# A change to a kernel

A Trainium2 kernel in raw Bass. Each change is traced through the code before it is run; then its result is given, and at the end why.

## The inputs

From the reference program:

~~~python
kernel_name = 'mk_xattn_seq_d4_seqx_r8_132c3b'
~~~

The reference program's inputs, by name, type and shape:

~~~text
x: float32 [16, 56, 256]
ctx_1024: float32 [16, 1500, 128]
pos_1xS: int32 [1, 56]
mask_BxS_ik0: int32 [16, 56]
mask_BxS2_bk0: bool [16, 1500]
L0_xattn_ln_in_w: float32 [256]
L0_xattn_ln_post_attn_w: float32 [256]
L0_xattn_ln_post_cross_w: float32 [256]
L0_xattn_v_qkv: float32 [256, 768]
L0_xattn_l_qkv: float32 [256, 768]
L0_xattn_v_dense: float32 [256, 256]
L0_xattn_l_dense: float32 [256, 256]
L0_xattn_cq_w: float32 [256, 128]
L0_xattn_ckv_w: float32 [128, 256]
L0_xattn_cdense_w: float32 [128, 256]
L0_xattn_v_gate: float32 [256, 688]
L0_xattn_v_up: float32 [256, 688]
L0_xattn_v_down: float32 [688, 256]
L0_xattn_l_gate: float32 [256, 688]
L0_xattn_l_up: float32 [256, 688]
L0_xattn_l_down: float32 [688, 256]
L1_xattn_W_mem: float32 [256, 128]
L1_xattn_W_gate: float32 [256, 512]
L1_xattn_b_gate: float32 [256]
L1_xattn_norm_w: float32 [256]
L2_xattn_ln_q_g: float32 [256]
L2_xattn_ln_q_b: float32 [256]
L2_xattn_Wq: float32 [256, 1024]
L2_xattn_Wkv: float32 [128, 2048]
L2_xattn_Wo: float32 [1024, 256]
L2_xattn_attn_gate: float32 [1]
L2_xattn_ln_ff_g: float32 [256]
L2_xattn_ln_ff_b: float32 [256]
L2_xattn_W1: float32 [256, 1024]
L2_xattn_W2: float32 [1024, 256]
L2_xattn_ff_gate: float32 [1]
L3_xattn_ln_q_g: float32 [256]
L3_xattn_ln_q_b: float32 [256]
L3_xattn_Wq: float32 [256, 1024]
L3_xattn_Wkv: float32 [128, 2048]
L3_xattn_Wo: float32 [1024, 256]
L3_xattn_attn_gate: float32 [1]
L3_xattn_ln_ff_g: float32 [256]
L3_xattn_ln_ff_b: float32 [256]
L3_xattn_W1: float32 [256, 1024]
L3_xattn_W2: float32 [1024, 256]
L3_xattn_ff_gate: float32 [1]
~~~

## The kernel

This version passes the check below. Parts that the changes do not touch are left out, as marked.

~~~python
from contextlib import ExitStack
import numpy as np
import concourse.bass as bass
from concourse import mybir
F32 = mybir.dt.float32
BF16 = mybir.dt.bfloat16
F16 = mybir.dt.float16
I32 = mybir.dt.int32
U8 = mybir.dt.uint8
ALU = mybir.AluOpType
ACT = mybir.ActivationFunctionType
AX_X = mybir.AxisListType.X
P = 128
B, S, D = 16, 56, 256
T = B * S
HT = T // 2
HB = B // 2
KD = D // P
# ... lines 19 to 22 left out
TK = CK // KT
HEADS = 16
# ... lines 25 to 34 left out
QG = 4
GR = P // QG
GC = HEADS // QG * S
# ... lines 38 to 41 left out
SHIFT = UP * UP
STACKED = 16 * 3 * QG
QP = 64
VECTORS = ["L0_xattn_ln_in_w", "L0_xattn_ln_post_cross_w", "L0_xattn_ln_post_attn_w", "L1_xattn_b_gate",
           "L1_xattn_norm_w"] + [f"L{n}_xattn_{v}" for n in (2, 3) for v in ("ln_q_g", "ln_q_b", "ln_ff_g", "ln_ff_b")]
# ... lines 47 to 51 left out
def constants():
    ident = np.eye(P, dtype=np.float32)
    mean = np.full((P, P), 1.0 / D, np.float32)
# ... lines 55 to 80 left out
    parts = {"ident": ident, "mean": mean, "turn": turn, "causal": causal, "head16": head16, "quad": quad,
# ... lines 82 to 145 left out
def half(h):
    return slice(h * HT, (h + 1) * HT)
def build(nc, a, out):
    ctx = ExitStack()
    with ctx:
# ... lines 151 to 153 left out
        def sem(name):
            if name not in sems:
                sems[name] = ctx.enter_context(nc.semaphore(name))
            return sems[name]
# ... lines 158 to 161 left out
        bank = [psum[:, i, :] for i in range(8)]
        const = sb("const", [P, nconst])
        K = {n: const[:, s:e] for n, (s, e) in where.items()}
        ident, mean = K["ident"], K["mean"]
# ... lines 166 to 168 left out
        X = sb("X", [P, KD, T])
        XN = sb("XN", [P, KD, T])
        XA = sb("XA", [P, KD, T])
        XB = sb("XB", [P, KD, T])
        std = sb("std", [P, T])
# ... lines 174 to 221 left out
        z_sum = [XN[:, k, :] for k in range(2)]
        z_qh = pe_q[0][:, 0:T // 2].bitcast(F16)
        z_ql = pe_q[0][:, T // 2:T].bitcast(F16)
        z_dh, z_dl = (t[:, :, :].rearrange("p k t -> p (k t)").bitcast(F16)
                      .rearrange("p (b h s) -> p b h s", b=B, h=4) for t in (XB, XN))
# ... lines 227 to 232 left out
        y_diag_all = XN[:, 1, :].bitcast(BF16)
        y_diag = [y_diag_all[:, p * QH:(p + 1) * QH] for p in range(2)]
        y_wide = XN[:, 0, 0:QH]
# ... lines 236 to 256 left out
        z_raw = XA[:, 0, 0:2 * GC].rearrange("p (x h s) -> p x h s", x=2, h=4)
        z_half = XA[:, 0, 2 * GC:3 * GC].rearrange("p (x h s) -> p x h s", x=2, h=2)
        z_few = XA[:, 0, 3 * GC:3 * GC + 2 * S].rearrange("p (x s) -> p x s", x=2)
# ... lines 260 to 283 left out
        def vector(name, k, l=None):
            return vec[:, VECTORS.index(name), k:k + 1]
# ... lines 286 to 288 left out
        def wait_alone(eng, name, value):
            eng.wait_ge(sem(name), value)
            eng.sem_inc(sem("waits_alone"), 1)
# ... lines 292 to 296 left out
        def emptied(eng, tag):
            n, bk, engine, count, old = ev.at[tag]
            eng.wait_ge(sem("emptied_" + engine), count)
        def take(eng, tag):
            n, bk, engine, count, old = ev.at[tag]
            eng.wait_ge(sem("acc_ready"), n + 1)
            return bank[bk]
# ... lines 304 to 326 left out
            with eng.If(n > 1):
                with eng.Fori(1, n) as i:
                    tail(b, p, base + i - 1, i - 1)
                    first(b, p, base + i, i, word)
                    main(b, p, base + i, i, word)
            between()
            tail(b, p, base + n - 1, n - 1)
            return base + n
        def over_walks(eng, N, begin, attend):
            begin(0, 0)
            attend(0, 0, False, True)
            with eng.Fori(0, N // 2 - 1) as i:
                attend(2 * i + 1, 1, True, True)
                attend(2 * i + 2, 0, True, True)
            attend(N - 1, 1, True, False)
        def ahead(b, t):
            if b == 0 and t < 2:
                at = (2 * t + 2, 2 * t + 3)
            else:
                at = (4 + t,)
            return [(b + 1 + k // UNITS, k % UNITS) for k in at if b + 1 + k // UNITS < B]
# ... lines 348 to 353 stand in the diff
        SUMS = NT - 3
        ADDED = NT - SUMS
        KR = 3 * GR + QG
        SLOTS = 4
        HALF = HEADS * S // 2
        PARTS = 2 * KT
        EXTRA = 49
        def over_batches(eng, step):
            with eng.Fori(0, B // SLOTS - 1) as i:
                for s in range(SLOTS):
                    step(SLOTS * i + s, s, True, True, True, True)
            for s in range(SLOTS):
                step(B - SLOTS + s, s, s < 3, s < 2, s < 1, True)
        def chunk_word(eng, b):
            word = entry(eng, T_WORD + b, 2 ** (W_FIRST + 2) - 1, 1)
            n = (word & (2 * CHUNKS - 1)).with_bounds(min_val=1, max_val=CHUNKS)
            before = (word >> W_MORE) & (2 ** (W_FIRST - W_MORE) - 1)
            return n, before, (word >> W_FIRST) & (CHUNKS - 1)
        def walks(eng, more, step):
            with eng.If(more < 1):
                for b in range(B):
# ... lines 375 to 388 left out
        def _(sp):
# ... lines 390 to 395 left out
            load(const[:, :], a["const"], "const_in")
            load(vec[:, :, :], a["vectors"], "const_in")
            load(gates[:, :], a["gates"], "const_in")
            load(X[:, :, :], a["xT"].rearrange("(k p) t -> p k t", p=P), "x_in")
# ... lines 400 to 469 left out
            for l in range(2):
# ... lines 471 to 476 left out
                if l == 0:
                    sp.wait_ge(sem("block_done"), 1)
# ... lines 479 to 498 left out
            for h in range(2):
                emptied(sp, ("ff2", 1, h, KD - 1))
                sp.dma_start(dst[:, :, half(h)], X[:, :, half(h)]).then_inc(sem("out_done"), 16)
            sp.wait_ge(sem("out_done"), 32)
        @block.gpsimd
        def _(pool):
# ... lines 505 to 518 left out
            def stage_tokens(i, p):
                pool.wait_ge(sem("sa_vT"), i + 1)
                for bb in range(2):
                    t0 = i * PR + bb * S
                    for m in range(2):
                        last = nc.gpsimd.tensor_tensor(
# ... lines 525 to 527 left out
                last.then_inc(sem("sa_staged"), 1)
# ... lines 529 to 653 left out
        def _(act):
            for x, c in CFG.items():
                act.sem_inc(sem(x + "_expd"), 2)
                act.sem_inc(sem(x + "_pT"), 2)
                act.sem_inc(sem(x + "_rows"), 2 * c["rounds"])
            act.sem_inc(sem("x2_expd"), 3)
            act.sem_inc(sem("x2_out"), 2)
            act.sem_inc(sem("sa_out"), 1)
            act.sem_inc(sem("m_rows"), 1)
            act.wait_ge(sem("const_in"), 48)
            nc.scalar.activation(gates[:, :], gates[:, :], ACT.Tanh).then_inc(sem("gates_ready"), 1)
# ... lines 665 to 670 left out
            def roots(tag, eps):
                for h in range(2):
                    act.wait_ge(sem(tag + "_var"), h + 1)
                    nc.scalar.activation(std[:, half(h)], bank[6 + h][:, 0:HT], ACT.Sqrt,
                                         bias=eps[:, :]).then_inc(sem(tag + "_std"), 1)
            def square(tag, l, h):
                act.wait_ge(sem(tag + "_centred"), 2 * l + h + 1)
                nc.scalar.activation(XB[:, :, half(h)], XN[:, :, half(h)], ACT.Square).then_inc(sem(tag + "_sq"), 1)
            def root(tag, l, h):
                act.wait_ge(sem(tag + "_var"), 2 * l + h + 1)
                nc.scalar.activation(std[:, half(h)], bank[5 + 2 * h][:, 0:HT], ACT.Sqrt, bias=eps5[:, :])\
# ... lines 682 to 685 left out
            def high_query(h, head, l):
                src = take(act, ("qk", l, h, head))
                nc.scalar.activation(y_q[:, HB * h:HB * (h + 1), 0, head * S:(head + 1) * S],
                                     src[:, 0:HT].rearrange("p (b s) -> p b s", b=HB), ACT.Copy, scale=UP)\
                    .then_inc(sem("q_high"), 1)
            squares("n1", lambda e, h: e.wait_ge(sem("x_in"), 16), X)
            roots("n1", eps6)
            act.sem_inc(sem("sa_pT"), 1)
            def sa_stage(i, p):
# ... lines 695 to 697 left out
                for d in range(2):
                    last = nc.scalar.activation(s_v[p][:, :, :, d, 0:S].rearrange("p b m s -> p m b s"), tokens(4),
                                                ACT.Copy)
                last.then_inc(sem("sa_staged_qv"), 1)
            def sa_exps(i, p):
                act.wait_ge(sem("sa_shifted"), i + 1)
                nc.scalar.activation(s_p[p], s_p[p], ACT.Exp, scale=float(HD0) ** -0.5).then_inc(sem("sa_exp"), 1)
            def sa_turned(i, p):
                act.wait_ge(sem("sa_turned"), i + 1 + 2)
                act.wait_ge(sem("sa_ctx"), i + 1)
                for j in range(2):
                    last = nc.scalar.activation(s_pT[p][:, 4 * j:4 * j + 4, :],
                                                bank[3 + j][:, :].rearrange("p (r q) -> p r q", r=4), ACT.Copy)
                last.then_inc(sem("sa_pT"), 1)
            def sa_attended(i):
                act.wait_ge(sem("sa_ctx"), i + 1 + 2)
                dst = XN[:, :, bass.ds(i * PR, PR)].rearrange("p m (b q) -> p m b q", b=2)
                nc.scalar.activation(dst, bank[5][:, 0:4 * S].rearrange("p (b m q) -> p m b q", b=2, m=2), ACT.Copy)\
                    .then_inc(sem("sa_out"), 1)
            def sa_turn(i, p, first=False, last=False, behind=True):
                if behind:
                    sa_stage(i + 2, p)
                if not last:
# ... lines 721 to 736 left out
            sa_turn(HB - 1, 1, last=True, behind=False)
            sa_attended(HB - 1)
            squares("n2", lambda e, h: emptied(e, ("dense0", h, 1)), X)
            roots("n2", eps6)
            act.sem_inc(sem("z_probs"), 2)
            def shifts(b):
                act.wait_ge(sem("z_turned"), b + 1)
                turned = bank[7][3 * GR:KR, 0:GC].rearrange("p (g n) -> p g n", g=1).to_broadcast([QG, QG, GC])
                nc.scalar.activation(QS[3 * GR:KR, :, b, :], turned, ACT.Copy, scale=1.0 / SHIFT)\
                    .then_inc(sem("z_shifts"), 1)
            def high_keys(b, c, bk=7):
# ... lines 748 to 751 left out
                nc.scalar.activation(z_kh[b % 2][:, c * PC:(c + 1) * PC], bank[bk][:, 0:PC], ACT.Copy, scale=UP)\
                    .then_inc(sem("z_kh"), 1)
            def values(b, c, bk=7):
# ... lines 755 to 757 left out
                nc.scalar.activation(z_v[b % 2][0:TK, 4 * c:4 * c + 4, :],
                                     bank[bk][0:TK, :].rearrange("p (t c) -> p t c", t=4), ACT.Copy)\
                    .then_inc(sem("z_values"), 1)
            def exps(b, t):
# ... lines 762 to 772 left out
                nc.scalar.activation(z_p[t % 4][0:TK, :].rearrange("p (k n) -> p k n", k=2), psum[0:TK, s:s + 2, 0:2 * GC],
                                     ACT.Exp, scale=float(CHD0) ** -0.5 / (UP * UP)).then_inc(sem("z_probs"), 1)
            def evacuate(b):
# ... lines 776 to 778 left out
                nc.scalar.activation(z_raw.rearrange("p x h s -> p (x h s)"), bank[6][:, 0:2 * GC], ACT.Copy)\
# ... lines 780 to 784 left out
            for h in range(4):
                last = nc.scalar.activation(z_dh[:, :, h, :], XA[:, 0, :].rearrange("p (b s) -> p b s", b=B), ACT.Copy,
                                            scale=K["quad"][:, h:h + 1])
            last.then_inc(sem("z_high"), 1)
# ... lines 789 to 874 left out
            squares("n3", lambda e, h: emptied(e, ("cdense", h, 1)), X)
            roots("n3", eps6)
            for h in range(2):
                for m in range(MT):
                    emptied(act, ("gate", h, m))
                    g = XN[0:P if m < MT - 1 else MR, m % 2, half(h)]
                    nc.scalar.activation(g, g, ACT.Silu).then_inc(sem("silu"), 1)
            for h in range(2):
                copy(("q1", h), XA[:, 0, half(h)], scale=float(D) ** -0.5)
# ... lines 884 to 887 left out
            for h in range(2):
                for m in range(KD):
                    copy(("mgate", h, m), XN[:, m, half(h)], func=ACT.Sigmoid, bias=vector("L1_xattn_b_gate", m))
            squares("n4", lambda e, h: e.wait_ge(sem("fused"), h + 1), XN)
            roots("n4", eps6)
# ... lines 893 to 905 left out
            square("nq", 0, 0)
            root("nq", 0, 0)
            for l in range(2):
                queries(l, 0, {0: lambda: square("nq", l, 1), 2: lambda: root("nq", l, 1)})
                queries(l, 1, {})
                def exps(u, b, c):
                    t, g = u // 2, u % 2
                    nc.scalar.activation(y_pT[t][0:TK, g * HALF:(g + 1) * HALF], bank[2 + u % 3][0:TK, 0:HALF], ACT.Exp,
                                         bias=y_bias[0:TK, bass.ds(b * NT + c * KT + t, 1)], scale=1.0 / SHIFT)\
                        .then_inc(sem("x2_expd"), 1)
                following = [None]
                def step(b, s, nxt, nxt2, nxt3, several):
# ... lines 918 to 926 left out
                    def extra(x, i):
                        c = entry(act, T_LIST + i * B + b, CHUNKS - 1)
                        extra_step(act, x, 22)
                        nc.scalar.activation(y_alpha[0:PR, :], y_step[0:PR, :], ACT.Exp, scale=1.0 / SHIFT)\
                            .then_inc(sem("x2_extra"), 1)
                        for u in range(PARTS):
                            extra_step(act, x, 29 + 3 * u)
                            t, g = u // 2, u % 2
                            nc.scalar.activation(y_pT[t][0:TK, g * HALF:(g + 1) * HALF], bank[2 + u % 3][0:TK, 0:HALF],
                                                 ACT.Exp, bias=y_bias[0:TK, bass.ds(b * NT + c * KT + t, 1)],
                                                 scale=1.0 / SHIFT).then_inc(sem("x2_extra"), 1)
# ... lines 938 to 949 left out
                hidden(l, 1, {2: lambda: square("nq", 1, 0), 3: lambda: root("nq", 1, 0)} if l == 0 else {})
        @block.vector
        def _(dve):
            for x in CFG:
                dve.sem_inc(sem(x + "_added"), 4)
            dve.sem_inc(sem("x2_rowmax"), 2)
            dve.sem_inc(sem("x2_den"), 1)
            dve.sem_inc(sem("x2_dsum"), 2)
            V = nc.vector
            step = [0, 0]
            def then(ins):
                step[1] += 1
                ins.then_inc(sem("dve_step"), 1)
                dve.wait_ge(sem("dve_step"), step[0] + step[1])
# ... lines 964 to 969 left out
            then(V.tensor_scalar(is1, ints, 1.0, None, ALU.is_equal))
            is1v, vmv = is1.rearrange("p (b s) -> p b s", b=B), vm[:, :].rearrange("p (b s) -> p b s", b=B)
            V.tensor_tensor(vmv[:, :, 0:S - 1], is1v[:, :, 0:S - 1], is1v[:, :, 1:S], ALU.mult)
            then(V.memset(vmv[:, :, S - 1:S], 0.0))
            def weigh(tag, w):
                for h in range(2):
                    for k in range(KD):
                        last = V.tensor_scalar(XN[:, k, half(h)], X[:, k, half(h)], vector(w, k), None, ALU.mult)
                    last.then_inc(sem(tag + "_ready"), 1)
            def inverse_roots(tag):
                for h in range(2):
                    dve.wait_ge(sem(tag + "_std"), h + 1)
                    then(V.reciprocal(std[:, half(h)], std[:, half(h)]))
            def normalise(tag, src, dst, w):
                for h in range(2):
                    dve.wait_ge(sem(tag + "_std"), h + 1)
                    then(V.reciprocal(std[:, half(h)], std[:, half(h)]))
                    for k in range(KD):
                        last = V.scalar_tensor_tensor(dst[:, k, half(h)], src[:, k, half(h)], vector(w, k),
                                                      std[:, half(h)], ALU.mult, ALU.mult)
                    last.then_inc(sem(tag + "_ready"), 1)
            def by_expert(tag, h):
                for k in range(KD):
                    last = V.tensor_tensor(XA[:, k, half(h)], XN[:, k, half(h)], vm[:, half(h)], ALU.mult)
                then(last)
                for k in range(KD):
                    last = V.tensor_tensor(XB[:, k, half(h)], XN[:, k, half(h)], XA[:, k, half(h)], ALU.subtract)
                last.then_inc(sem(tag), 1)
            def add_to_x(tag, m, h, gate=None):
                src = take(dve, tag)
                if gate is None:
                    inc_empty(V.tensor_tensor(X[:, m, half(h)], X[:, m, half(h)], src[:, 0:HT], ALU.add))
                else:
                    inc_empty(V.scalar_tensor_tensor(X[:, m, half(h)], src[:, 0:HT], gate, X[:, m, half(h)],
# ... lines 1004 to 1010 left out
            def leave(h, m):
                src = take(dve, ("qkv", h, m))
                inc_empty(V.tensor_tensor(qkv[:, m, half(h)], src[:, 0:HT], std[:, half(h)], ALU.mult))
# ... lines 1014 to 1016 left out
            then(V.tensor_scalar(posf[0:S, :], posi[0:S, :], float(S - 1), 0.0, ALU.min, ALU.max))
# ... lines 1018 to 1021 left out
            then(V.tensor_copy(maskf[0:B, :], masku[0:B, :]))
            any4, any1, none, go, place, many = (small[0:B, 0:4], small[0:B, 4:5], small[0:B, 5:6], small[0:B, 6:10],
                                                 small[0:B, 10:14], small[0:B, 14:15])
            then(V.tensor_reduce(any4, maskf[0:B, :].rearrange("p (c k) -> p c k", c=CHUNKS), AX_X, ALU.max))
            then(V.tensor_reduce(any1, any4, AX_X, ALU.max))
            then(V.tensor_scalar(none, any1, -1.0, 1.0, ALU.mult, ALU.add))
            then(V.tensor_scalar(go, any4, none, None, ALU.max))
            then(V.tensor_reduce(many, go, AX_X, ALU.add))
            V.memset(small[ONE_AT:ONE_AT + 1, 14:15], 1.0)
            for c in range(1, CHUNKS):
                then(V.tensor_tensor(place[:, c:c + 1], place[:, c - 1:c], go[:, c - 1:c], ALU.add))
            for m in range(4, 3 * KD):
                leave(0, m)
            for j in range(CHUNKS):
                is_j, numbered = small[0:B, 20:24], small[0:B, 24:28]
                then(V.tensor_scalar(is_j, place, float(j), None, ALU.is_equal))
                then(V.tensor_tensor(is_j, is_j, go, ALU.mult))
                for c in range(CHUNKS):
                    last = V.tensor_scalar(numbered[:, c:c + 1], is_j[:, c:c + 1], float(c), None, ALU.mult)
                then(last)
                then(V.tensor_reduce(small[0:B, 16 + j:17 + j], numbered, AX_X, ALU.add))
            then(V.tensor_scalar(maskf[0:B, :], maskf[0:B, :], -1.0, BIG, ALU.add, ALU.mult))
            V.tensor_scalar(biasb[0:B, :], maskf[0:B, :], any1, None, ALU.mult)
            then(V.tensor_scalar(small[:, 30:31], small[:, 4:5], D * float(HDX) ** -0.5, None, ALU.mult))
# ... lines 1046 to 1048 left out
            for m in range(3 * KD):
                leave(1, m)
                if m == SETUP_AT:
# ... lines 1052 to 1057 left out
                    then(V.tensor_copy(masktf[0:TK, :], masktu[0:TK, :]))
                    then(V.tensor_scalar(masktf[0:TK, :], masktf[0:TK, :], -1.0, BIG / 0.125, ALU.add, ALU.mult))
                    then(V.tensor_tensor(y_bias[0:TK, :].rearrange("p (b t) -> p b t", b=B),
# ... lines 1061 to 1065 left out
            for h in range(2):
                for m in range(2 * KD):
                    src = take(dve, ("turn", h, m))
                    V.tensor_tensor(by_seq(XN[:, m % 2, half(h)]), by_seq(src[:, 0:HT]), bs(sinT), ALU.mult)
                    then(V.tensor_tensor(by_seq(qkv[:, m, half(h)]), by_seq(qkv[:, m, half(h)]), bs(cosT), ALU.mult))
                    inc_empty(V.tensor_tensor(qkv[:, m, half(h)], qkv[:, m, half(h)], XN[:, m % 2, half(h)], ALU.add))
            dve.sem_inc(sem("sa_masked"), 1)
            dve.sem_inc(sem("sa_vbd"), 1)
# ... lines 1074 to 1076 left out
            def sa_shift(i, p, count):
                dve.wait_ge(sem("sa_scores"), i + 1)
                dve.wait_ge(sem("sa_turned"), i + 1)
                for m in range(2):
                    last = V.tensor_tensor(s_p[p][:, 8 * m:8 * m + 8, :],
# ... lines 1082 to 1084 left out
                last.then_inc(sem("sa_masked"), 1)
                dve.wait_ge(sem("sa_masked"), i + 2)
                V.tensor_reduce(s_mx, s_p[p], AX_X, ALU.max).then_inc(sem("dve_step"), 1)
                dve.wait_ge(sem("dve_step"), count + 1)
# ... lines 1089 to 1091 left out
                for j in range(2):
                    src = bank[2][QP * j:QP * j + QP, :].rearrange("p (b r i d) -> p b r i d", b=2, r=PAIRS, i=2)
                    last = V.tensor_copy(s_vbd[p][QP * j:QP * j + QP, :, :, HD0 * j:HD0 * j + HD0], src[:, :, :, j, :])
                last.then_inc(sem("sa_vbd"), 1)
            def sa_divide(i, p, count):
                dve.wait_ge(sem("sa_exp"), i + 1)
                V.tensor_reduce(s_sum, s_p[p], AX_X, ALU.add).then_inc(sem("dve_step"), 1)
                dve.wait_ge(sem("dve_step"), count + 1)
                V.reciprocal(s_inv, s_sum).then_inc(sem("dve_step"), 1)
                dve.wait_ge(sem("dve_step"), count + 2)
# ... lines 1102 to 1121 left out
            for h in range(2):
                src = take(dve, ("cq", h))
                inc_empty(V.scalar_tensor_tensor(XA[:, 0, half(h)], src[:, 0:HT], UP, std[:, half(h)],
                                                 ALU.mult, ALU.mult))
            def low_keys(b, c, bk=7):
# ... lines 1127 to 1130 left out
                V.scalar_tensor_tensor(z_kl[b % 2][:, at], bank[bk][:, 0:PC], UP, z_kh[b % 2][:, at],
# ... lines 1132 to 1145 left out
            def invert(b):
                dve.wait_ge(sem("z_one_each"), b + 1)
                V.reciprocal(z_few[:, 1, :], z_few[:, 1, :]).then_inc(sem("z_inverted"), 1)
            for h in range(2):
                emptied(dve, ("cq", h))
            then(V.tensor_copy(z_qh, XA[:, 0, :]))
            then(V.tensor_tensor(z_ql, XA[:, 0, :], z_qh, ALU.subtract))
            for h in range(4):
                last = V.tensor_scalar(z_dl[:, :, h, :], z_ql.rearrange("p (b s) -> p b s", b=B),
                                       K["quad"][:, h:h + 1], None, ALU.mult)
            last.then_inc(sem("z_low"), 1)
# ... lines 1157 to 1179 left out
            def attention(x, l, total):
# ... lines 1181 to 1224 left out
                def attend(b, p, before, behind):
# ... lines 1226 to 1228 left out
                    V.reciprocal(rl[p][0:M, 0:n], lsum[p][0:M, 0:n]).then_inc(sem(x + "_inverse"), 1)
# ... lines 1230 to 1239 left out
            then(V.tensor_tensor(std_v, std[:, :], vm[:, :], ALU.mult))
            then(V.tensor_tensor(std_l, std[:, :], std_v, ALU.subtract))
            for h in range(2):
                for m in range(MT):
                    r = P if m < MT - 1 else MR
                    g = XN[0:r, m % 2, half(h)]
                    src = take(dve, ("gate", h, m))
                    inc_empty(V.tensor_tensor(g, src[0:r, 0:HT], std[0:r, half(h)], ALU.mult))
                    src = take(dve, ("up", h, m))
                    dve.wait_ge(sem("silu"), MT * h + m + 1)
                    then(V.tensor_tensor(g, g, src[0:r, 0:HT], ALU.mult))
                    V.tensor_tensor(hv[0:r, m, half(h)], g, std_v[0:r, half(h)], ALU.mult)
                    inc_empty(V.tensor_tensor(hl[0:r, m, half(h)], g, std_l[0:r, half(h)], ALU.mult))
            for h in range(2):
                for m in range(KD):
                    add_to_x(("down", h, m), m, h)
            attention("x1", 0, None)
            for h in range(2):
                for m in range(KD):
                    emptied(dve, ("mgate", h, m))
                    then(V.tensor_tensor(XN[:, m, half(h)], XN[:, m, half(h)], XA[:, m, half(h)], ALU.mult))
# ... lines 1261 to 1270 stand in the diff
                dve.wait_ge(sem(tag + "_mean"), 2 * l + h + 1)
                for k in range(KD):
                    last = V.tensor_tensor(XN[:, k, half(h)], X[:, k, half(h)], bank[4 + 2 * h][:, 0:HT], ALU.subtract)
                last.then_inc(sem(tag + "_centred"), 1)
            def inverse_root(tag, l, h, part):
                dve.wait_ge(sem(tag + "_std"), 2 * l + h + 1)
                at = slice(h * HT + part * HT // 2, h * HT + (part + 1) * HT // 2)
                then(V.reciprocal(std[:, at], std[:, at]))
            def scale(tag, l, h, g, b):
                for k in range(KD):
                    last = V.tensor_tensor(XN[:, k, half(h)], XN[:, k, half(h)], std[:, half(h)], ALU.mult)
                then(last)
                for k in range(KD):
                    last = V.tensor_scalar(XN[:, k, half(h)], XN[:, k, half(h)], xvec(g, k, l), xvec(b, k, l),
                                           ALU.mult, ALU.add)
                last.then_inc(sem(tag + "_ready"), 1)
            def norm(tag, l, h, g, b):
                centre(tag, l, h)
                for part in range(2):
                    inverse_root(tag, l, h, part)
                scale(tag, l, h, g, b)
# ... lines 1292 to 1298 left out
                        for j in range(2):
                            head = 2 * (m - 1) + j
                            dve.wait_ge(sem("q_high"), 2 * HEADS * l + HEADS * h + head + 1)
                            src = bank[ev.at[("qk", l, h, head)][1]]
                            high, low = (y_q[:, HB * h:HB * (h + 1), x, head * S:(head + 1) * S] for x in range(2))
                            inc_empty(V.scalar_tensor_tensor(low, by_seq(src[:, 0:HT]), UP, high, ALU.mult, ALU.subtract))
                    if m in between:
                        between[m]()
            def projected(l, h, between):
                dve.wait_ge(sem("x2_inverted"), 2 * ((B + 1) * l + 1 + HB * (h + 1)))
                for m in range(XT):
                    src = take(dve, ("av", l, h, m))
                    inverse = y_den[:, 1 + HB * h:1 + HB * (h + 1), m * S:(m + 1) * S]
                    inc_empty(V.tensor_tensor(by_seq(XA[:, m % 2, half(h)]), by_seq(src[:, 0:HT]), inverse, ALU.mult))
                    if m in between:
                        between[m]()
                for m in range(KD):
                    dve.wait_ge(sem("wo_ready"), 4 * l + 2 * h + m + 1)
                    V.scalar_tensor_tensor(X[:, m, half(h)], bank[4 + 2 * h + m][:, 0:HT], gates[:, 2 * l:2 * l + 1],
                                           X[:, m, half(h)], ALU.mult, ALU.add).then_inc(sem("attended"), 1)
                dve.wait_ge(sem("attended"), 4 * l + 2 * h + 2)
            def fed_forward(l, h):
# ... lines 1321 to 1327 stand in the diff
                queries(l, 1, {})
                def maximum(b, p, j):
                    wait_at(dve, "x2_scores", PAIRS * (l * B + b) + j + 1)
                    V.tensor_reduce(y_max[p][0:PR, j:j + 1], bank[j % 2][0:PR, 0:CK], AX_X, ALU.max, negate=True)\
                        .then_inc(sem("x2_rowmax"), 1)
                def denominators(k):
                    wait_at(dve, "x2_dn", l * (B + 1) + k + 1)
                    V.tensor_copy(y_den[:, bass.ds(k, 1), :].rearrange("p b n -> p (b n)"), bank[7][:, 0:HALF])\
                        .then_inc(sem("x2_den"), 1)
                    wait_at(dve, "x2_den", l * (B + 1) + k + 2)
                def invert(k, g):
                    part = y_den[:, bass.ds(k, 1), g * HALF // 2:(g + 1) * HALF // 2].rearrange("p b n -> p (b n)")
                    V.reciprocal(part, part).then_inc(sem("x2_inverted"), 1)
                def add_tiles(b):
                    wait_at(dve, "x2_expd", PARTS * (l * B + b) + 4 + 3)
                    V.tensor_tensor(y_sum[0:TK, :], y_pT[0][0:TK, :], y_pT[1][0:TK, :], ALU.add)\
                        .then_inc(sem("x2_dsum"), 1)
                def add_last(b):
                    wait_at(dve, "x2_expd", PARTS * (l * B + b) + PARTS + 3)
                    wait_at(dve, "x2_dsum", 2 * (l * B + b) + 3)
                    V.tensor_tensor(y_sum[0:TK, :], y_sum[0:TK, :], y_pT[2][0:TK, :], ALU.add)\
                        .then_inc(sem("x2_dsum"), 1)
                def batch(b, s, nxt, nxt2, nxt3, several):
# ... lines 1351 to 1361 left out
                    def extra(x, i):
# ... lines 1363 to 1375 left out
                        for g in range(2):
                            half_g = slice(g * HALF, (g + 1) * HALF)
                            V.tensor_copy(y_wide[:, half_g], bank[2 + g][:, 0:HALF])
                            last = V.tensor_tensor(y_sum[0:TK, half_g], y_sum[0:TK, half_g], bank[2 + g][0:TK, 0:HALF],
                                                   ALU.mult)
                        last.then_inc(sem("x2_extra"), 1)
                        extra_step(dve, x, 27)
                        for g in range(2):
                            half_g = slice(g * HALF, (g + 1) * HALF)
                            last = V.tensor_tensor(y_sofar[:, half_g], bank[5 + g][:, 0:HALF], y_wide[:, half_g], ALU.mult)
                        last.then_inc(sem("x2_extra"), 1)
# ... lines 1387 to 1403 left out
                projected(l, 1, {1: lambda: centre("nf", l, 0), 4: lambda: inverse_root("nf", l, 0, 0),
                                 5: lambda: inverse_root("nf", l, 0, 1), 6: lambda: scale("nf", l, 0, 2, 3)})
                norm("nf", l, 1, 2, 3)
                fed_forward(l, 0)
                if l == 0:
                    norm("nq", 1, 0, 0, 1)
                fed_forward(l, 1)
        @block.tensor
        def _(pe):
            pe.sem_inc(sem("x2_pv"), PARTS)
            pe.sem_inc(sem("x2_extra"), 1)
            for x, c in CFG.items():
                pe.sem_inc(sem(x + "_scores"), 1)
                pe.sem_inc(sem(x + "_turned"), 2)
                pe.sem_inc(sem(x + "_pv"), 2)
                pe.sem_inc(sem(x + "_oT"), 2 * c["rounds"])
            for name in ("sa_vT", "sa_turned", "sa_ctx"):
                pe.sem_inc(sem(name), 2)
            def product(tag, parts):
                n, bk, engine, count, old = ev.at[tag]
                if old is not None:
                    emptied(pe, old)
                for i, (w, m) in enumerate(parts):
                    mm = pe.matmul(bank[bk][0:w.shape[-1], 0:HT], w, m, start=(i == 0), stop=(i == len(parts) - 1))
# ... lines 1428 to 1430 left out
            def average(tag, what, src, ready, sq=None):
                for h in range(2):
                    ready(h)
                    for k in range(KD):
                        mm = pe.matmul(bank[6 + h][:, 0:HT], mean, sq[h][:, k] if sq else src[:, k, half(h)], start=(k == 0),
                                       stop=(k == KD - 1))
                    mm.then_inc(sem(tag + what), 1)
            def variance(tag):
                average(tag, "_var", XB, lambda h: pe.wait_ge(sem(tag + "_sq"), h + 1),
                        sq0 if tag in ("n1", "n2", "n3") else None)
            def half_mean(tag, h):
                for k in range(KD):
                    mm = pe.matmul(bank[4 + 2 * h][:, 0:HT], mean, X[:, k, half(h)], start=(k == 0), stop=(k == KD - 1))
                mm.then_inc(sem(tag + "_mean"), 1)
            def half_variance(tag, l, h):
                pe.wait_ge(sem(tag + "_sq"), 2 * l + h + 1)
                for k in range(KD):
                    mm = pe.matmul(bank[5 + 2 * h][:, 0:HT], mean, XB[:, k, half(h)], start=(k == 0), stop=(k == KD - 1))
                mm.then_inc(sem(tag + "_var"), 1)
            pe.wait_ge(sem("const_in"), 48)
            variance("n1")
            pe.wait_ge(sem("qkv_in"), 32)
            for h in range(2):
                pe.wait_ge(sem("experts1"), h + 1)
                for m in range(3 * KD):
# ... lines 1456 to 1463 left out
                    pe.matmul(bank[4][:, PR:PR + B], mean, R[:, 13880:13880 + B], start=True, stop=True)
# ... lines 1465 to 1529 left out
            variance("n2")
            for h in range(2):
                pe.wait_ge(sem("n2_ready"), h + 1)
                product(("cq", h), [(w_cq[:, k], XN[:, k, half(h)]) for k in range(KD)])
            def keys(b, c, side, bk=7):
# ... lines 1535 to 1543 left out
                mm = pe.matmul(bank[bk][:, at], w_ck, z_ctx[b % 2][:, c * PC:(c + 1) * PC][:, at], start=True, stop=True)
                if side == 1:
                    mm.then_inc(sem("z_k"), 1)
            def values(b, c, side, bk=7):
# ... lines 1548 to 1553 left out
                for j in range(2 * side, 2 * side + 2):
                    t = 4 * c + j
                    mm = pe.matmul(bank[bk][0:TK, j * C:(j + 1) * C], z_ctx[b % 2][:, t * TK:(t + 1) * TK], w_cv,
# ... lines 1557 to 1584 left out
            def scores(b, t):
# ... lines 1586 to 1589 left out
                for g in range(QG):
                    mm = pe.matmul(bank[2 * (t % 2) + g // 2][0:TK, g % 2 * GC:(g % 2 + 1) * GC],
                                   KS[0:KR, b % 2, g, t * TK:(t + 1) * TK], QS[0:KR, g, b, :], start=True, stop=True)
                mm.then_inc(sem("z_scores"), 1)
            def sums(b, i):
                if i == ADDED - 1:
                    pe.wait_ge(sem("z_sums"), SUMS * (b + 1))
                part = z_p[(SUMS + 1 + i) % 4] if i < ADDED - 1 else z_sum[b % 2]
                for g in range(QG):
                    mm = pe.matmul(bank[6][g * GR:(g + 1) * GR, GC:2 * GC], z_ones[0:TK, :],
                                   part[0:TK, g * GC:(g + 1) * GC], start=(i == 0), stop=(i == ADDED - 1))
                mm.then_inc(sem("z_added"), 1)
            def attended(b, t):
                if t == 0 and b > 0:
                    pe.wait_ge(sem("z_evacuated"), b)
                if t % 4 == 0:
                    pe.wait_ge(sem("z_values"), PIECES * b + t // 4 + 1)
                pe.wait_ge(sem("z_probs"), NT * b + t + 1 + 2)
                for g in range(QG):
                    q, cols = slice(g * GR, (g + 1) * GR), slice(g * GC, (g + 1) * GC)
                    mm = pe.matmul(bank[6][q, 0:GC], z_v[b % 2][0:TK, t, q], z_p[t % 4][0:TK, cols],
                                   start=(t == 0), stop=(t == NT - 1))
                mm.then_inc(sem("z_pv"), 1)
            def warm(bk, n):
                for _ in range(n):
                    pe.matmul(bank[bk][:, 0:GC], mean, X[:, 0, 0:GC], start=True, stop=True)
            pe.wait_ge(sem("z_clear"), 1)
            for m in range(KD):
                emptied(pe, ("dense0", 1, m))
            for c in range(PIECES):
                for side in range(2):
                    keys(0, c, side, FIRST_KEYS[c])
            pe.wait_ge(sem("n2_std"), 2)
            for c in range(PIECES):
                for side in range(2):
                    values(0, c, side, FIRST_VALUES[c])
            for h in range(2):
                emptied(pe, ("cq", h))
            warm(0, WARM)
            pe.wait_ge(sem("z_high"), 1)
            for k in range(UNITS):
                if k == 1:
                    pe.wait_ge(sem("z_kl"), 2)
                elif k == 2:
                    pe.wait_ge(sem("z_kl"), 3)
                    pe.wait_ge(sem("z_values"), 2)
                unit(0, k, FIRST_UNITS[k % 3])
                if k in KEYS_BEHIND:
                    for side in range(2):
                        keys(1, KEYS_BEHIND[k], side)
                elif k > 1:
                    warm(6, 1)
            turn_maxima(0)
            unit(1, 0)
            warm(6, 2)
            pe.wait_ge(sem("z_queries"), STACKED)
            pe.wait_ge(sem("z_shift_rows"), 16)
            scores(0, 0)
            unit(1, 1)
            for b in range(B):
                for t in range(NT):
                    for m, k in ahead(b, t)[0:1]:
                        unit(m, k)
                    if b + 1 < B and t == TURN_AT:
                        turn_maxima(b + 1)
                    for turn in range(2):
                        if b + 1 < B and t in VALUES_AT and VALUES_AT[t][1] != turn:
                            values(b + 1, *VALUES_AT[t])
                        if b + 2 < B and t in KEYS_AT and KEYS_AT[t][1] != turn:
                            keys(b + 2, *KEYS_AT[t])
                        if turn == 0 and t + 1 < NT:
                            scores(b, t + 1)
                        elif turn == 0 and b + 1 < B:
                            scores(b + 1, 0)
# ... lines 1664 to 1674 stand in the diff
                n, M, rounds, per, N = c["pairs"], c["rows"], c["rounds"], c["per"], c["walks"]
                U = n if c["masked"] else CHUNKS * n
                def scores(b, p, e0, i, u, cid, landed):
                    g, j = e0 * n + u, u % n
                    if u == 0:
                        pe.wait_ge(sem(f"xchunk_in{p}" if c["masked"] else f"m_ctx{p}"), landed)
                    pe.wait_ge(sem(x + "_expd"), g + 1)
                    if not c["masked"]:
                        for j in range(2):
                            mm = pe.matmul(bank[u % 2][QP * j:QP * (j + 1), 0:CK], m_q[p][:, j, :],
                                           m_ctxT[p][j][:, u * CK:(u + 1) * CK], start=True, stop=True)
                    else:
                        pe.matmul(bank[u % 2][0:M, 0:CK], pe_q[p][:, j * M:(j + 1) * M], ctxT[p],
                                  start=True, stop=False)
                        mm = pe.matmul(bank[u % 2][0:M, 0:CK],
                                       selb[:, :, :].rearrange("p b m -> p (b m)")[:, bass.ds(b * PR, M)],
                                       biasb[:, bass.ds(cid * CK, CK)], start=False, stop=True)
                    mm.then_inc(sem(x + "_scores"), 1)
                def turn(e0, u):
                    g = e0 * n + u
                    pe.wait_ge(sem(x + "_expd"), g + 1 + 2)
                    pe.wait_ge(sem(x + "_pT"), g + 1)
# ... lines 1697 to 1780 left out
            variance("n3")
# ... lines 1782 to 1785 left out
                    r = P if m < MT - 1 else MR
                    for g, name in enumerate(("gate", "up")):
                        product((name, h, m), [(features(w_gu[:, 2 * g + x, k], m, r), src[:, k, half(h)])
                                               for x, src in enumerate((XA, XB)) for k in range(KD)])
            for h in range(2):
                emptied(pe, ("up", h, MT - 1))
                for m in range(KD):
                    product(("down", h, m), [
                        (w_down[0:(P if k < MT - 1 else MR), x, k, m * P:(m + 1) * P],
                         src[0:(P if k < MT - 1 else MR), k, half(h)])
                        for x, src in enumerate((hv, hl)) for k in range(MT)])
            pe.wait_ge(sem("m_in"), 48)
            for h in range(2):
                emptied(pe, ("down", h, 1))
                product(("q1", h), [(m_w[:, k], X[:, k, half(h)]) for k in range(KD)])
            emptied(pe, ("q1", 1))
            attention("x1", 0, None, None, None)
            for h in range(2):
                for m in range(KD):
                    product(("mc", h, m), [(features(m_wT, m), XB[:, 0, half(h)])])
            for h in range(2):
                emptied(pe, ("mc", h, 1))
# ... lines 1808 to 1816 stand in the diff
                if l == 0:
                    pe.wait_ge(sem("n4_ready"), h + 1)
                else:
                    emptied(pe, ("ff2", 0, h, KD - 1))
                half_mean("nq", h)
            def queries(l, h, between):
                pe.wait_ge(sem("nq_ready"), 2 * l + h + 1)
                for m in range(XT + 1):
                    if m < XT:
                        product(("q", l, h, m), [(features(x_wq[:, k], m), XN[:, k, half(h)]) for k in range(KD)])
                    if m >= 1:
                        emptied(pe, ("q", l, h, m - 1))
                        for j in range(2):
                            rows_j = slice(HDX * j, HDX * (j + 1))
                            product(("qk", l, h, 2 * (m - 1) + j),
                                    [(x_wkT[rows_j, m - 1, :], XA[rows_j, (m - 1) % 2, half(h)])])
                    if m in between:
                        between[m]()
            def projected(l, h, between):
                for m in range(XT + 1):
                    if m < XT:
                        n, bk, engine, count, old = ev.at[("av", l, h, m)]
                        emptied(pe, old)
                        for j in range(2):
                            mm = pe.matmul(bank[bk][HDX * j:HDX * (j + 1), 0:HT],
                                           x_wv[:, (2 * m + j) * HDX:(2 * m + j + 1) * HDX],
                                           rows[:, HB * h:HB * (h + 1), 2 * m + j, :], start=True, stop=True)
                        mm.then_inc(sem("acc_ready"), 1)
                    if m in between:
                        between[m]()
                    if m >= 1:
                        k = m - 1
                        emptied(pe, ("av", l, h, k))
                        for mo in range(KD):
                            mm = pe.matmul(bank[4 + 2 * h + mo][:, 0:HT], features(x_wo[:, k], mo),
                                           XA[:, k % 2, half(h)], start=(k == 0), stop=(k == XT - 1))
                            if k == XT - 1:
                                mm.then_inc(sem("wo_ready"), 1)
            def forward_mean(l, h):
                pe.wait_ge(sem("attended"), 4 * l + 2 * h + 2)
                half_mean("nf", h)
            def hidden(l, h, between):
                pe.wait_ge(sem("nf_ready"), 2 * l + h + 1)
                for m in range(FF // P):
                    product(("ff1", l, h, m), [(features(x_w1[:, k], m), XN[:, k, half(h)]) for k in range(KD)])
                    if m in between:
                        between[m]()
                emptied(pe, ("ff1", l, h, FF // P - 1))
# ... lines 1865 to 1871 stand in the diff
                queries(l, 1, {})
                def scores_of(b, s, c, j):
                    pe.matmul(bank[j % 2][0:PR, 0:CK], y_q[:, bass.ds(b, 1), 0, j * PR:(j + 1) * PR]
                              .rearrange("p b n -> p (b n)"), y_k[:, s, 0, 0:CK], start=True, stop=False)
                    return pe.matmul(bank[j % 2][0:PR, 0:CK],
                                     selb[:, :, :].rearrange("p b m -> p (b m)")[:, bass.ds(b * PR, PR)],
                                     biasb[:, bass.ds(c * CK, CK)], start=False, stop=True)
                def maxima(b, s, c, j):
                    if j == 0:
                        wait_at(pe, "x2_split", l * B + b + 1)
                    wait_at(pe, "x2_rowmax", PAIRS * (l * B + b) + j + 1)
                    scores_of(b, s, c, j).then_inc(sem("x2_scores"), 1)
                def turned_scores(b, s, u):
                    t, g = u // 2, u % 2
                    dst, at = bank[2 + u % 3][0:TK, 0:HALF], slice(t * TK, (t + 1) * TK)
                    q = [y_q[:, bass.ds(b, 1), x, g * HALF:(g + 1) * HALF].rearrange("p b n -> p (b n)") for x in range(2)]
                    pe.matmul(dst, y_k[:, s, 0, at], q[0], start=True, stop=False)
                    pe.matmul(dst, y_k[:, s, 0, at], q[1], start=False, stop=False)
                    pe.matmul(dst, y_k[:, s, 1, at], q[0], start=False, stop=False)
                    return pe.matmul(dst, onesb[0:PR, 0:TK], y_diag[s % 2][0:PR, g * HALF:(g + 1) * HALF],
                                     start=False, stop=True)
# ... lines 1893 to 1976 left out
                if l == 0:
                    hidden(l, 1, {1: lambda: query_mean(1, 0), 4: lambda: half_variance("nq", 1, 0)})
                else:
                    hidden(l, 1, {})
def arrange(x, ctx_1024, pos_1xS, mask_BxS_ik0, mask_BxS2_bk0, **w):
# ... lines 1982 to 1985 left out
    arrays = {
# ... lines 1987 to 1990 left out
        "const": constants()[0],
# ... lines 1992 to 2020 left out
~~~

## The check

Each version is built for the chip and then run in the instruction-level simulator with its race detector on. The run must end, and the outputs must be finite and agree with the reference within bounds. A version can fail by a data race, a semaphore race, a deadlock, NaN or inf, wrong values, a read of memory that it has not written, or a refusal by the build. The simulator fills memory that was never written with NaN and refuses most reads of bytes that still belong to an earlier tile. The race detector takes semaphore waits and drains, with what follows from them, as order. Queue order serves between TensorE's matmuls and transposes, except in the row-tile case below; on another engine it does not order a compute instruction's write after an earlier compute instruction's read, whatever the distance. It also counts as data races, when nothing orders them, two engines on one PSUM bank and 32-partition quadrant, reads included; two matmuls from different row tiles of one tiling mode into one bank and quadrant; and two Pool instructions in which different Q7 cores both read or both write the same 16 partitions, the cores being counted from each operand's start partition. A wait on an engine's compute instruction covers its earlier compute instructions. Most reads of SBUF or PSUM bytes last written under another tensor's name are refused, padding included.

## Change 1, to the kernel above

~~~diff
--- before.py
+++ after.py
@@ -348,6 +348,7 @@
         FIRST_KEYS, FIRST_VALUES, FIRST_UNITS = (4, 5, 2), (3, 6, 7), (0, 4, 2)
         KEYS_BEHIND = {3: 0, 6: 1, 9: 2}
         WARM = 6
+        COOL = 3
         VALUES_AT = {0: (0, 0), 1: (0, 1), 2: (1, 0), 3: (1, 1), 4: (2, 0), 5: (2, 1)}
         KEYS_AT = {6: (0, 0), 7: (0, 1), 9: (1, 0), 10: (1, 1), 11: (2, 0), 12: (2, 1)}
         TURN_AT = 8
@@ -1261,10 +1262,6 @@
                     last = V.tensor_tensor(XN[:, m, half(h)], XN[:, m, half(h)], X[:, m, half(h)], ALU.add)
                 last.then_inc(sem("fused"), 1)
             dve.wait_ge(sem("fused"), 2)
-            normalise("n4", XN, X, "L1_xattn_norm_w")
-            dve.wait_ge(sem("n4_ready"), 2)
-            dve.wait_ge(sem("gates_ready"), 1)
-            dve.sem_inc(sem("block_done"), 1)
             more = entry(dve, T_MORE, MORE)
             V.memset(y_sum, 1.0).then_inc(sem("x2_first_sum"), 1)
             def centre(tag, l, h):
@@ -1321,7 +1318,25 @@
                 for m in range(KD):
                     add_to_x(("ff2", l, h, m), m, h, gates[:, 2 * l + 1:2 * l + 2])
                 emptied(dve, ("ff2", l, h, KD - 1))
-            norm("nq", 0, 0, 0, 1)
+            def normalised(h):
+                then(V.reciprocal(std[:, half(h)], std[:, half(h)]))
+            def fused_scale(h):
+                for k in range(KD):
+                    last = V.scalar_tensor_tensor(X[:, k, half(h)], XN[:, k, half(h)], vector("L1_xattn_norm_w", k),
+                                                  std[:, half(h)], ALU.mult, ALU.mult)
+                last.then_inc(sem("n4_ready"), 1)
+            for h in range(2):
+                dve.wait_ge(sem("n4_std"), h + 1)
+                normalised(h)
+                if h == 1:
+                    centre("nq", 0, 0)
+                fused_scale(h)
+            dve.wait_ge(sem("n4_ready"), 2)
+            dve.wait_ge(sem("gates_ready"), 1)
+            dve.sem_inc(sem("block_done"), 1)
+            for part in range(2):
+                inverse_root("nq", 0, 0, part)
+            scale("nq", 0, 0, 0, 1)
             for l in range(2):
                 queries(l, 0, {0: lambda: centre("nq", l, 1), 3: lambda: inverse_root("nq", l, 1, 0),
                                4: lambda: inverse_root("nq", l, 1, 1), 5: lambda: scale("nq", l, 1, 0, 1)})
@@ -1664,11 +1679,14 @@
                     attended(b, t)
                     for m, k in ahead(b, t)[1:2]:
                         unit(m, k)
+                    if b == B - 1 and t >= COOL:
+                        warm(7, 1)
                 sums(b, 0)
                 if b + 2 < B:
                     keys(b + 2, *KEYS_AT[NT])
                 for i in range(1, ADDED):
                     sums(b, i)
+            warm(7, 10)
             pe.wait_ge(sem("z_done"), B)
             def attention(x, l, total, even, odd):
                 c = CFG[x]
@@ -1808,9 +1826,10 @@
                 for m in range(KD):
                     product(("mgate", h, m), [(features(m_gate[:, k], m), X[:, k, half(h)]) for k in range(KD)]
                             + [(features(m_gate[:, KD + k], m), XA[:, k, half(h)]) for k in range(KD)])
-            variance("n4")
             pe.wait_ge(sem("table_ready"), 1)
             more = entry(pe, T_MORE, MORE)
+            variance("n4")
+            warm(4, 10)
             pe.wait_ge(sem("ones_ready"), 1)
             pe.wait_ge(sem("x2_first_sum"), 1)
             def query_mean(l, h):
@@ -1865,7 +1884,9 @@
                 for m in range(KD):
                     product(("ff2", l, h, m), [(features(x_w2[:, k], m), hid[:, k, half(h)]) for k in range(FF // P)])
             query_mean(0, 0)
+            warm(5, 3)
             half_variance("nq", 0, 0)
+            warm(7, 10)
             for l in range(2):
                 pe.wait_ge(sem("xatt_in"), 80 * l + 80)
                 queries(l, 0, {0: lambda: query_mean(l, 1), 2: lambda: half_variance("nq", l, 1)})
~~~

### Trace

1. The hunks, in order.
- Hunk 1 adds `COOL = 3`.
- Hunk 2 removes from VectorE `normalise("n4", XN, X, ...)`, the waits on `n4_ready` 2 and `gates_ready` 1, and the `block_done` increment. `entry(dve, T_MORE, MORE)` and the `y_sum` memset now follow the `fused` wait directly.
- Hunk 3 rebuilds these further down and splits `norm("nq", 0, 0, 0, 1)`, with `centre("nq", 0, 0)` placed before `fused_scale(1)`. It touches `std`, `X`, `XN`, bank 4, `n4_std`, `n4_ready`, `nq_mean`, `nq_centred`, `nq_std`.
- Hunk 4 adds `warm(7, 1)` at b = 15, t ≥ 3, and `warm(7, 10)` before the `z_done` wait: TensorE writes `bank[7][:, 0:GC]` and reads `X[:, 0, 0:GC]`.
- Hunk 5 moves `variance("n4")` behind `table_ready` and `entry`, and adds `warm(4, 10)`.
- Hunk 6 adds `warm(5, 3)` and `warm(7, 10)` around `half_variance("nq", 0, 0)`.

2. Shapes. GC = 16 // 4 × 56 = 224, HT = 448. A warm is a [128, 128] by [128, 224] fp32 matmul from SBUF into one bank, under 512 columns, so it is legal. It reads `X` columns 0 to 223, which lie in half 0.

3. Hunk 4, bank 7. Does a ScalarE or VectorE read of bank 7 overlap `warm(7, 1)` at b = 15?
- `high_keys` and `low_keys` last read bank 7 for batch 15, produced at b = 13.
- `values` and `shifts` last read it for batch 15, produced at b = 14.
- `attended(15, t)`, where t % 4 is 0, waits `z_values` ≥ PIECES × 15 + t // 4 + 1. At t = 0 with three pieces that is 46, covering only piece 0 of batch 15.
- The first warm follows `attended(15, 3)`, which waits `z_probs` ≥ 15·NT + 6, that is ScalarE's `exps(15, 3)`. A wait on that instruction covers ScalarE's earlier ones.
- ScalarE's loop over batches is left out, so the place of `values(15, 2)` and `shifts(15)` before `exps(15, 3)` cannot be read. The wait that ties `scores(15, ·)` to `z_kl` is left out as well.
No fault is shown by printed lines; the point stays open. `X` is written next by `add_to_x` of "cdense", behind a later TensorE `acc_ready`, which covers these warm reads.

4. Hunk 2, the moved memset of `y_sum`. It now issues before the `n4_std` waits. The alias of `y_sum` is among the left-out lines, so an overlap with `XB` or `XA` cannot be tested. The `entry` read of the table keeps `fused` 2 before it; its own wait is left out.

5. Hunk 5, `warm(4, 10)` and its read of `X`. TensorE runs `variance("n4")`: h = 0 waits `n4_sq` 1, writes bank 6, raises `n4_var` to 1; h = 1 waits `n4_sq` 2, writes bank 7, raises `n4_var` to 2. Then come ten warms reading `X[:, 0, 0:224]`, with no wait and no increment of their own.
- VectorE at h = 0 waits `n4_std` 1, then `fused_scale(0)` writes `X[:, 0, half(0)]`, columns 0 to 447.
- Is the write ordered after the warm reads? `n4_std` 1 comes from ScalarE's `roots`, which waited `n4_var` 1. That covers TensorE only up to the h = 0 variance matmuls, which precede the warms. It does not.
- Is the read ordered after the write? The last TensorE waits before the warms are `table_ready` and `n4_sq` 2. `n4_sq` 2 follows `fused` 2, which VectorE raises before `fused_scale(0)`. The first TensorE wait on `n4_ready` is in `query_mean(0, 0)`, after the warms, `ones_ready` and `x2_first_sum`.
Neither direction has a semaphore. A TensorE read and a VectorE write of `X[:, 0, 0:224]` are unordered. The Trainium skill, "Trainium Architecture — The Big Picture", states that engines run independently and are ordered only through semaphores. The result of a warm is unused, but the detector counts accesses, not use.

6. `warm(4, 10)` and bank 4. Whether bank 4 is among the `product` banks depends on `ev`, which is left out. The mgate evacuations precede `fused` 2 through `emptied(dve, ("mgate", h, m))`, and `n4_sq` 2 carries that to TensorE, so those are ordered. `half_mean("nq", 0)` later writes bank 4 with `start=True` at k = 0, in TensorE queue order.

7. Hunk 3, `centre("nq", 0, 0)`. It waits `nq_mean` 1, which needs `n4_ready` 1, raised by `fused_scale(0)` earlier on VectorE; no cycle forms. It writes `XN` half 0, last read by `fused_scale(0)`. The chain `n4_ready` 1 → `half_mean` → `nq_mean` 1 orders that write after the read, and also the read of `X` half 0. `fused_scale(1)` reads `XN` half 1 only, a disjoint range.

8. `std` and `XB`. ScalarE's `root("nq", 0, 0)` writes `std` half 0 after `nq_var` 1, which follows `nq_sq` 1, `nq_centred` 1 and so `fused_scale(0)`'s read. `square("nq", 0, 0)` writes `XB` half 0 after ScalarE's wait on `n4_var` 2, which covers the variance reads. `normalised(1)` ends with `then`, so `fused_scale(1)` reads a finished `std` half 1. The `then` count is unchanged: two reciprocals for n4, two parts and one scale for nq.

9. Hunk 6. `warm(5, 3)` follows the wait on `n4_ready` 1, so its `X` half 0 read comes after `fused_scale(0)`; VectorE meanwhile reads bank 4, not bank 5. `half_variance` restarts bank 5 with `start=True`. `warm(7, 10)` follows the wait on `nq_sq` 1, raised by ScalarE after `roots("n4")` read bank 7, so that read is covered. `block_done` still follows `n4_ready` 2, and `gates_ready` is still awaited before any `gates` use.

10. Weighing. Steps 7 to 9 close on printed waits. Steps 3, 4 and 6 rest partly on left-out lines; a fault there would most likely be an unordered access too, and step 3 would be met earlier. The fault of step 5 holds on every schedule: `warm(4, 10)` reads `X[:, 0, 0:224]` while `fused_scale(0)` writes it, with no semaphore path either way. The run is expected to stop on a data race.

Verdict before the run: it fails with a data race (chance of passing: 4 in 100).

### Result

The version failed with a data race.

~~~text
RaceCondition: Single-core race (core 0)
WRITE(X) without proper synchronization with prior op READ(X) which is PE instruction #3557, but this WRITE is only synchronized with PE instructions through #3545.
Prior Instruction I-21957 :  PE Matmult out=[dt.float32@psum_set+2048:[[4096, 128], [1, 224]]] in=[dt.float32@X_set:[[1792, 128], [1, 224]], dt.float32@const_set+128:[[750, 128], [1, 128]]] start_tensor_calc=True stop_tensor_calc=True tile_size=(128, 128) tile_position=(0, 0) 
Current Instruction I-13226 : DVE TensorScalarPtr wait:S[dve_step]>=98 out=[dt.float32@X_set:[[1792, 128], [1, 448]]] in=[dt.float32@XN_set:[[1792, 128], [1, 448]], dt.float32@vec_set+8:[[26, 128], [1, 1]], dt.float32@std_set:[[896, 128], [1, 448]]] op0=AluOpType.mult reverse0=False op1=AluOpType.mult reverse1=False apply_transpose=False is_tensor_scalar_addr=False is_scalar_tensor_tensor=True is_tensor_tensor_scan=False negate_second_output=False 
~~~

## Trying a fix

Step 5 found it: `psum_set+2048` is bank 4, so PE #3557 is a `warm(4, 10)` matmul reading `X`; the DVE write of 448 columns is `fused_scale(0)`, covered only through #3545. The warms need an operand nobody rewrites: `const`, already waited for.

~~~diff
--- before.py
+++ after.py
@@ -1628,5 +1628,5 @@
             def warm(bk, n):
                 for _ in range(n):
-                    pe.matmul(bank[bk][:, 0:GC], mean, X[:, 0, 0:GC], start=True, stop=True)
+                    pe.matmul(bank[bk][:, 0:GC], mean, const[:, 0:GC], start=True, stop=True)
             pe.wait_ge(sem("z_clear"), 1)
             for m in range(KD):
~~~

No warm touches `X` any more, so `fused_scale(0)` has no warm read to wait for. `const[:, 0:GC]` is loaded whole behind `const_in` 48, and no printed line writes it later. Counts, banks and order stay as they were. The remaining risk lies behind the first fault: where `ones_ready` is raised is left out, and a tie to `block_done` would deadlock `centre("nq", 0, 0)`. That is unlikely, so a pass is expected. Chance of passing: 82 in 100.

The patched version passed the check.

The patched version passed, though it was not run on a chip. The patch cures the fault by removing the `X` read and adds no order. Every added warm stays; the earlier warms also change operand. The forecast's deadlock over `ones_ready` did not occur. Another place to mend, not run here, is `warm(4, 10)` alone, moved between the `n4_ready` wait of `query_mean(0, 0)` and its `half_mean`, which writes the bank 4 result that `centre` reads. The single run tested no hunk alone.

## Why change 1 failed

The rule that decides the case stands in the check and the message: a write and another engine's read of the same bytes must be ordered, one way or the other, by semaphore waits or drains. In the kernel before the change, the warms ran after `emptied(pe, ("dense0", 1, m))` and before the "cdense" products, whose `acc_ready` VectorE awaited before writing `X` again. The overlap would be real on a chip, but the code discards the product, so only the checker objects.

The trace in hindsight. Step 5 decided it, and its finding held.

Steps 3, 4 and 6 rested on left-out lines: ScalarE's batch loop and the `z_kl` wait, the alias of `y_sum`, and `ev`. The patched version differs in the operand of `warm` and keeps the bank 7 warms, the moved memset and the bank 4 writes, so in the simulator these three doubts were no faults. No second fault showed.

To carry over. When a dummy warm-up matmul is added or moved, check its SBUF operands like any other read: find the next writer of those bytes on another engine and see whether its waits reach an increment on the dummy or on a later TensorE compute instruction, or whether a TensorE wait before the dummy covers that write.
